# Second expert pass: results scaled per slot and scatter-added into the output, replacing the scatter, reload and final add

A Trainium2 kernel in raw Bass, reviewed for correctness before it was run.

## The reference

~~~python
import numpy as np
import jax
import jax.numpy as jnp
def _softmax(x, axis=-1):
    return jax.nn.softmax(x, axis=axis)
def _gelu(x):
    return jax.nn.gelu(x, approximate=True)
def _silu(x):
    return jax.nn.silu(x)
def _sigmoid(x):
    return jax.nn.sigmoid(x)
def _layernorm(x, axis=-1, eps=1e-05):
    m = jnp.mean(x, axis=axis, keepdims=True)
    v = jnp.var(x, axis=axis, keepdims=True)
    return (x - m) / jnp.sqrt(v + eps)
def _scatter_add(tgt, idx, src, axis=0):
    return tgt.at[idx].add(src)
def _segment_sum(src, seg, n):
    return jax.ops.segment_sum(src, seg, n)
kernel_name = 'mk_macaron_d1_jaxref_r8_20af90'
def setup_inputs(seed: int=0):
    np.random.seed(seed)
    _w = jnp.asarray
    def _L0_attn_setup():
        import jax, jax.numpy as jnp
        import numpy as np
        D_MODEL = 128
        NUM_HEADS = 4
        EXPAND_K = 1.0
        EXPAND_V = 2.0
        KEY_DIM = int(D_MODEL * EXPAND_K)
        VALUE_DIM = int(D_MODEL * EXPAND_V)
        HEAD_K = KEY_DIM // NUM_HEADS
        HEAD_V = VALUE_DIM // NUM_HEADS
        CHUNK = 64
        EPS = 1e-05
        ROPE_BASE = 10000.0
        def _apply_rotary(q, k):
            d = q.shape[-1]
            half = d // 2
            inv_freq = 1.0 / ROPE_BASE ** (jnp.arange(0, d, 2, dtype=jnp.float32) / d)
            t = jnp.arange(q.shape[1], dtype=jnp.float32)
            freqs = t[:, None] * inv_freq[None, :]
            cos = jnp.cos(freqs)[None, :, None, :]
            sin = jnp.sin(freqs)[None, :, None, :]
            def rot(x):
                x1, x2 = (x[..., :half], x[..., half:])
                return jnp.concatenate([x1 * cos - x2 * sin, x2 * cos + x1 * sin], axis=-1)
            return (rot(q), rot(k))
        def _chunk_retention(q, k, v, gamma):
            B, T, H, dk = q.shape
            dv = v.shape[-1]
            C = CHUNK
            N = T // C
            qc = q.reshape(B, N, C, H, dk).transpose(1, 0, 3, 2, 4)
            kc = k.reshape(B, N, C, H, dk).transpose(1, 0, 3, 2, 4)
            vc = v.reshape(B, N, C, H, dv).transpose(1, 0, 3, 2, 4)
            i = jnp.arange(C, dtype=jnp.float32)
            cross_dec = gamma[:, None] ** (i + 1.0)
            k_dec = gamma[:, None] ** (C - 1.0 - i)
            diff = i[:, None] - i[None, :]
            mask = jnp.where(diff >= 0, gamma[:, None, None] ** diff, 0.0)
            gC = gamma ** C
            def step(S, inp):
                qb, kb, vb = inp
                attn = jnp.einsum('bhid,bhjd->bhij', qb, kb) * mask
                o_intra = jnp.einsum('bhij,bhjv->bhiv', attn, vb)
                o_inter = jnp.einsum('bhid,bhdv->bhiv', qb * cross_dec[:, :, None], S)
                S_new = gC[:, None, None] * S + jnp.einsum('bhjd,bhjv->bhdv', kb * k_dec[:, :, None], vb)
                return (S_new, o_intra + o_inter)
            S0 = jnp.zeros((B, H, dk, dv), dtype=q.dtype)
            _, o = jax.lax.scan(step, S0, (qc, kc, vc))
            return o.transpose(1, 0, 3, 2, 4).reshape(B, T, H, dv)
        key = jax.random.key(seed)
        ks = jax.random.split(key, 7)
        B, T = (4, 256)
        s = 0.02
        return {'x': jax.random.normal(ks[0], (B, T, D_MODEL), dtype=jnp.float32), 'Wq': jax.random.normal(ks[1], (KEY_DIM, D_MODEL), dtype=jnp.float32) * s, 'Wk': jax.random.normal(ks[2], (KEY_DIM, D_MODEL), dtype=jnp.float32) * s, 'Wv': jax.random.normal(ks[3], (VALUE_DIM, D_MODEL), dtype=jnp.float32) * s, 'Wg': jax.random.normal(ks[4], (VALUE_DIM, D_MODEL), dtype=jnp.float32) * s, 'Wo': jax.random.normal(ks[5], (D_MODEL, VALUE_DIM), dtype=jnp.float32) * s, 'gnorm_w': jnp.ones((HEAD_V,), dtype=jnp.float32)}
    _L0_attn_in = _L0_attn_setup()
    def _L0_ffn_setup():
        import jax, jax.numpy as jnp
        import numpy as np
        E, D, F, GATE_DIM = (8, 128, 512, 16)
        B, T = (2, 256)
        key = jax.random.key(seed)
        ks = jax.random.split(key, 7)
        s = 0.02
        return {'hidden_states': jax.random.normal(ks[0], (B, T, D), dtype=jnp.float32), 'w_red': jax.random.normal(ks[1], (D, GATE_DIM), dtype=jnp.float32) * s, 'wg': jax.random.normal(ks[2], (E, GATE_DIM), dtype=jnp.float32), 'w1': jax.random.normal(ks[3], (E, D, F), dtype=jnp.float32) * s, 'b1': jax.random.normal(ks[4], (E, F), dtype=jnp.float32) * s, 'w2': jax.random.normal(ks[5], (E, F, D), dtype=jnp.float32) * s, 'b2': jax.random.normal(ks[6], (E, D), dtype=jnp.float32) * s}
    _L0_ffn_in = _L0_ffn_setup()
    _d = {'L0_attn_x': _L0_attn_in['x'], 'L0_attn_Wq': _L0_attn_in['Wq'], 'L0_attn_Wk': _L0_attn_in['Wk'], 'L0_attn_Wv': _L0_attn_in['Wv'], 'L0_attn_Wg': _L0_attn_in['Wg'], 'L0_attn_Wo': _L0_attn_in['Wo'], 'L0_attn_gnorm_w': _L0_attn_in['gnorm_w'], 'L0_ffn_w_red': _L0_ffn_in['w_red'], 'L0_ffn_wg': _L0_ffn_in['wg'], 'L0_ffn_w1': _L0_ffn_in['w1'], 'L0_ffn_b1': _L0_ffn_in['b1'], 'L0_ffn_w2': _L0_ffn_in['w2'], 'L0_ffn_b2': _L0_ffn_in['b2']}
    _x0 = _d['L0_attn_x']
    _d['L0_attn_x'] = jax.random.normal(jax.random.fold_in(jax.random.key(seed), 1), (8, 256, 128), dtype=_x0.dtype)
    del _x0
    return _d
def reference(L0_attn_x, L0_attn_Wq, L0_attn_Wk, L0_attn_Wv, L0_attn_Wg, L0_attn_Wo, L0_attn_gnorm_w, L0_ffn_w_red, L0_ffn_wg, L0_ffn_w1, L0_ffn_b1, L0_ffn_w2, L0_ffn_b2):
    def _L0_attn_ref(x, Wq, Wk, Wv, Wg, Wo, gnorm_w):
        import jax, jax.numpy as jnp
        import numpy as np
        D_MODEL = 128
        NUM_HEADS = 4
        EXPAND_K = 1.0
        EXPAND_V = 2.0
        KEY_DIM = int(D_MODEL * EXPAND_K)
        VALUE_DIM = int(D_MODEL * EXPAND_V)
        HEAD_K = KEY_DIM // NUM_HEADS
        HEAD_V = VALUE_DIM // NUM_HEADS
        CHUNK = 64
        EPS = 1e-05
        ROPE_BASE = 10000.0
        def _apply_rotary(q, k):
            d = q.shape[-1]
            half = d // 2
            inv_freq = 1.0 / ROPE_BASE ** (jnp.arange(0, d, 2, dtype=jnp.float32) / d)
            t = jnp.arange(q.shape[1], dtype=jnp.float32)
            freqs = t[:, None] * inv_freq[None, :]
            cos = jnp.cos(freqs)[None, :, None, :]
            sin = jnp.sin(freqs)[None, :, None, :]
            def rot(x):
                x1, x2 = (x[..., :half], x[..., half:])
                return jnp.concatenate([x1 * cos - x2 * sin, x2 * cos + x1 * sin], axis=-1)
            return (rot(q), rot(k))
        def _chunk_retention(q, k, v, gamma):
            B, T, H, dk = q.shape
            dv = v.shape[-1]
            C = CHUNK
            N = T // C
            qc = q.reshape(B, N, C, H, dk).transpose(1, 0, 3, 2, 4)
            kc = k.reshape(B, N, C, H, dk).transpose(1, 0, 3, 2, 4)
            vc = v.reshape(B, N, C, H, dv).transpose(1, 0, 3, 2, 4)
            i = jnp.arange(C, dtype=jnp.float32)
            cross_dec = gamma[:, None] ** (i + 1.0)
            k_dec = gamma[:, None] ** (C - 1.0 - i)
            diff = i[:, None] - i[None, :]
            mask = jnp.where(diff >= 0, gamma[:, None, None] ** diff, 0.0)
            gC = gamma ** C
            def step(S, inp):
                qb, kb, vb = inp
                attn = jnp.einsum('bhid,bhjd->bhij', qb, kb) * mask
                o_intra = jnp.einsum('bhij,bhjv->bhiv', attn, vb)
                o_inter = jnp.einsum('bhid,bhdv->bhiv', qb * cross_dec[:, :, None], S)
                S_new = gC[:, None, None] * S + jnp.einsum('bhjd,bhjv->bhdv', kb * k_dec[:, :, None], vb)
                return (S_new, o_intra + o_inter)
            S0 = jnp.zeros((B, H, dk, dv), dtype=q.dtype)
            _, o = jax.lax.scan(step, S0, (qc, kc, vc))
            return o.transpose(1, 0, 3, 2, 4).reshape(B, T, H, dv)
        B, T, _ = x.shape
        H = NUM_HEADS
        q = (x @ Wq.T).reshape(B, T, H, HEAD_K)
        k = (x @ Wk.T).reshape(B, T, H, HEAD_K)
        v = (x @ Wv.T).reshape(B, T, H, HEAD_V)
        g = (x @ Wg.T).reshape(B, T, H, HEAD_V)
        q, k = _apply_rotary(q, k)
        q = q * HEAD_K ** (-0.5)
        gamma = 1.0 - jnp.exp2(-5.0 - jnp.arange(H, dtype=jnp.float32))
        o = _chunk_retention(q, k, v, gamma)
        var = jnp.mean(o * o, axis=-1, keepdims=True)
        o = o * jax.lax.rsqrt(var + EPS) * gnorm_w
        o = o * (g * jax.nn.sigmoid(g))
        return o.reshape(B, T, H * HEAD_V) @ Wo.T
    def _L0_ffn_ref(hidden_states, w_red, wg, w1, b1, w2, b2):
        import jax, jax.numpy as jnp
        import numpy as np
        E, D, F, GATE_DIM = (8, 128, 512, 16)
        B, T = (2, 256)
        b, t, c = hidden_states.shape
        x = hidden_states.reshape(-1, c)
        red = x @ w_red
        wg_n = wg / jnp.maximum(jnp.linalg.norm(wg, axis=1, keepdims=True), 0.0001)
        logits = red @ wg_n.T
        gates = jax.nn.softmax(logits, axis=1)
        idx = jnp.argmax(gates, axis=1)
        scores = jnp.take_along_axis(gates, idx[:, None], axis=1)
        h = jax.nn.gelu(jnp.einsum('td,edf->etf', x, w1) + b1[:, None, :], approximate=False)
        y = jnp.einsum('etf,efd->etd', h, w2) + b2[:, None, :]
        out = jnp.take_along_axis(y, idx[None, :, None], axis=0)[0]
        out = out * scores
        return out.reshape(b, t, c)
    x = L0_attn_x
    x = x + 0.5 * _L0_ffn_ref(_layernorm(x, axis=-1), L0_ffn_w_red, L0_ffn_wg, L0_ffn_w1, L0_ffn_b1, L0_ffn_w2, L0_ffn_b2)
    x = x + _L0_attn_ref(_layernorm(x, axis=-1), L0_attn_Wq, L0_attn_Wk, L0_attn_Wv, L0_attn_Wg, L0_attn_Wo, L0_attn_gnorm_w)
    x = x + 0.5 * _L0_ffn_ref(_layernorm(x, axis=-1), L0_ffn_w_red, L0_ffn_wg, L0_ffn_w1, L0_ffn_b1, L0_ffn_w2, L0_ffn_b2)
    return x
_drawn_inputs = setup_inputs
def setup_inputs(seed=0):
    import zlib
    import numpy as np
    out = dict(_drawn_inputs(seed))
    spreads = {'L0_attn_gnorm_w': (1.0, 0.6)}
    factors = {'L0_ffn_w_red': 6.243,
     'L0_ffn_wg': 6.213,
     'L0_ffn_w1': 6.384,
     'L0_ffn_b1': 8.0,
     'L0_ffn_w2': 6.251,
     'L0_ffn_b2': 8.0}
    for name, (base, spread) in spreads.items():
        noise = np.random.default_rng([zlib.crc32(name.encode()), seed]).standard_normal(out[name].shape)
        drawn = base * np.exp(spread * noise) if base else spread * noise
        out[name] = jnp.asarray(drawn.astype(out[name].dtype))
    for name, factor in factors.items():
        out[name] = (out[name] * factor).astype(out[name].dtype)
    return out
~~~

## The kernel before

This version passed the check below.

Parts that the change does not touch are left out, as marked.

~~~python
from contextlib import ExitStack
import numpy as np
import concourse.bass as bass
from concourse import mybir
F32 = mybir.dt.float32
F16 = mybir.dt.float16
I32 = mybir.dt.int32
U32 = mybir.dt.uint32
ALU = mybir.AluOpType
ACT = mybir.ActivationFunctionType
AX = mybir.AxisListType
P = 128
SEQS, T, D = 8, 256, 128
TOKENS = SEQS * T
NT = TOKENS // P
TPS = T // P
E, F, GATE = 8, 512, 16
NF = F // P
NS = (TOKENS + E * (P - 1)) // P
HEADS, DK, DV = 4, 32, 64
VD = HEADS * DV
EPS = 1e-5
HEAD_COPIES = 64
ROW_SCALE = 16.0
WEIGHT_SCALE = 64.0
UNSCALE = 1.0 / (ROW_SCALE * WEIGHT_SCALE)
RSQRT_MAGIC = float(0x5F3759DF)
NEWTON_STEPS = 3
C_THRESH = 0
C_IOTA_E = C_THRESH + NT
C_IOTA_S = C_IOTA_E + E
C_BEFORE = C_IOTA_S + NS
C_TOKEN = C_BEFORE + E * E
C_BACK = C_TOKEN + NT
C_COLS = C_BACK + NS
def rope_tables():
    inv_freq = (1.0 / np.float32(10000.0) ** (np.arange(0, DK, 2, dtype=np.float32) / np.float32(DK))).astype(np.float32)
    angle = (np.arange(T, dtype=np.float32)[:, None] * inv_freq[None, :]).astype(np.float64)
    cos = np.tile(np.cos(angle).T, (2 * HEADS, 1))
    sin = np.tile(np.concatenate([-np.sin(angle).T, np.sin(angle).T]), (HEADS, 1))
# ... lines 41 to 56 left out
def half_constants():
    i = np.arange(P)
    tile, expert = i // E, i % E
    parts = [
# ... lines 61 to 63 left out
        np.tile(i, (P, 1)),
# ... lines 65 to 73 left out
class Counter:
    def __init__(self, engine, sem, step=1):
        self.engine, self.sem, self.step, self.count = engine, sem, step, 0
    def mark(self, instruction):
        instruction.then_inc(self.sem, self.step)
        self.count += self.step
        return (self.sem, self.count)
# ... lines 81 to 84 left out
def macaron(nc, x, w_proj, w_o, gnorm, w_redT, wg, w1, b1T, w2, b2, rope, consts, halves, masks, out):
    ctx = ExitStack()
    with ctx:
        ctx.enter_context(nc.allow_low_precision("float16 parts are exact splits"))
        def sb(name, shape, dt=F32):
            return ctx.enter_context(nc.sbuf_tensor(name, shape, dt))
        def ring(name, n, shape, dt=F32):
            return [sb(f"{name}{i}", shape, dt) for i in range(n)]
        def sem(name):
            return ctx.enter_context(nc.semaphore(name))
        def dma_counters(name, n):
            return [Counter(None, sem(f"{name}{i}"), 16) for i in range(n)]
        pe = Counter(nc.tensor, sem("tensor_done"))
        dve = Counter(nc.vector, sem("vector_done"))
        act = Counter(nc.scalar, sem("scalar_done"))
        pool = Counter(nc.gpsimd, sem("pool_done"))
        sp = nc.sync
        banks = [ctx.enter_context(nc.psum_tensor(f"bank{i}", [P, 512], F32)) for i in range(8)]
        emptied = [None] * 8
        c32 = sb("c32", [P, C_COLS])
        c16 = sb("c16", [P, 5 * P + E], F16)
        mask_sb = sb("mask_sb", [P, 4 * P + P // DV * HEAD_COPIES])
        rope_sb = sb("rope_sb", [P, 4 * T])
        ident16, before16, tile_before16, iota16, ones16 = (c16[:, k * P:(k + 1) * P] for k in range(5))
        expert16 = c16[:, 5 * P:5 * P + E]
        ident32, score_mask, head_rows = mask_sb[:, 0:P], mask_sb[:, P:4 * P], mask_sb[:, 4 * P:]
        x_sb = sb("x_sb", [P, NT, D])
        row_stats = sb("row_stats", [P, NT, 6])
        row_mean_var = sb("row_mean_var", [P, NT, 2])
        xnT = sb("xnT", [P, 2, TOKENS], F16)
        w_proj32 = sb("w_proj32", [P, 4 * P + 2 * VD])
        w_proj16 = sb("w_proj16", [P, 2, 4 * P + 2 * VD], F16)
        w_o_sb = sb("w_o_sb", [P, 2, D])
        gnorm_sb = sb("gnorm_sb", [P, 1])
        w_redT_sb = sb("w_redT_sb", [GATE, D])
        wg_sb = sb("wg_sb", [E, GATE])
        w_stage = sb("w_stage", [P, 2, E * F])
        w1_16 = sb("w1_16", [P, E * NF * 2 * P], F16)
        w2_16 = sb("w2_16", [P, E * NF * 2 * D], F16)
        b1_sb = sb("b1_sb", [P, E * NF])
        b2_sb = sb("b2_sb", [P, E * D])
        rows_dram = [nc.dram_tensor(f"rows{k}", [TOKENS, 2 * D], F16) for k in range(2)]
        y_by_slot = nc.dram_tensor("y_by_slot", [NS * P, D], F32)
        y_by_token = nc.dram_tensor("y_by_token", [NS * P + TOKENS, D], F32)
        def load(name, dst, src):
            return Counter(None, sem(f"load_{name}"), 16).mark(sp.dma_start(dst, src))
        LOADS = 2
        x_tiles = x.rearrange("(t p) d -> p t d", p=P)
        x_in = []
        for g in range(LOADS):
            n = NT // LOADS
            x_in.append(load(f"x{g}", x_sb[:, g * n:(g + 1) * n, :], x_tiles[:, g * n:(g + 1) * n, :]))
            if g == 0:
                wg_in = load("wg", wg_sb[:, :], wg)
                w_redT_in = load("w_redT", w_redT_sb[:, :], w_redT)
                masks_in = load("masks", mask_sb[:, :], masks)
                halves_in = load("halves", c16[:, :], halves)
        W_PARTS = 4
        ep = E // W_PARTS
        w1_in, w2_in = [], []
        for g in range(W_PARTS):
            cols = slice(g * ep * F, (g + 1) * ep * F)
            w1_in.append(load(f"w1_{g}", w_stage[:, 0, cols].rearrange("p (e f) -> p e f", e=ep),
                              w1[g * ep:(g + 1) * ep].rearrange("e d f -> d e f")))
        consts_in = load("consts", c32[:, :], consts)
        b1_in = load("b1", b1_sb[:, :], b1T)
        for g in range(W_PARTS):
            cols = slice(g * ep * F, (g + 1) * ep * F)
            w2_in.append(load(f"w2_{g}", w_stage[:, 1, cols].rearrange("p (m d) -> p m d", d=D),
                              w2[g * ep:(g + 1) * ep].rearrange("e (j p) d -> p (e j) d", p=P)))
        b2_in = load("b2", b2_sb[:, :], b2.rearrange("(o e) d -> o (e d)", o=1).broadcast_to([P, E * D]))
        proj_in = load("w_proj", w_proj32[:, :], w_proj)
        wo_in = load("w_o", w_o_sb[:, :, :], w_o.rearrange("(k p) d -> p k d", p=P))
        gnorm_in = load("gnorm", gnorm_sb[:, :], gnorm)
        rope_in = load("rope", rope_sb[:, :], rope)
        rs_val, rs_tmp, rs_out = sb("rs_val", [P, NT]), sb("rs_tmp", [P, NT]), sb("rs_out", [P, NT])
        rs_int = sb("rs_int", [P, NT], I32)
# ... lines 162 to 185 left out
        COL_GATE = NT // LOADS
# ... lines 187 to 194 left out
        def gate_weights(rs_ready):
# ... lines 196 to 210 left out
            m = act.mark(act.engine.activation(gate_w16[:, 0, :], gate_w32[:, :], ACT.Copy))
            pool.wait(m)
            return pool.mark(pool.engine.tensor_tensor(gate_w16[:, 1, :], gate_w32[:, :], gate_w16[:, 0, :], ALU.subtract)), scaled
        def weights_hi(hi, src, loaded):
            act.wait(loaded)
            scaled = act.mark(act.engine.activation(src, src, ACT.Copy, scale=WEIGHT_SCALE))
            act.wait(scaled)
            return act.mark(act.engine.activation(hi, src, ACT.Copy))
        def weights_lo(lo, src, hi, hi_ready, engine=pool):
            engine.wait(hi_ready)
            return engine.mark(engine.engine.tensor_tensor(lo, src, hi, ALU.subtract))
# ... lines 222 to 225 left out
        def expert_weights_hi(w16, which, g, loaded):
            src, hi, lo = expert_weights_views(w16, which, g)
            return weights_hi(hi, src, loaded)
        def expert_weights_lo(w16, which, g, hi_ready, engine=pool):
            src, hi, lo = expert_weights_views(w16, which, g)
            return weights_lo(lo, src, hi, hi_ready, engine)
        def split_expert_weights(w16, which, g, loaded):
            return expert_weights_lo(w16, which, g, expert_weights_hi(w16, which, g, loaded))
        def layernorm_stats(tiles, ready):
            marks = []
            for t, m in zip(tiles, ready):
# ... lines 237 to 247 left out
        ROW_BUFS = SEQS
# ... lines 249 to 253 left out
        xn16_stored = [None] * ROW_BUFS
        def normalise(seq, buf, col, rs_ready):
            n32 = xn32[buf]
            dve.wait(rs_ready, xn32_read[buf])
# ... lines 258 to 262 left out
        def rows_hi(buf, normalised):
            act.wait(normalised, xn16_transposed[buf], xn16_stored[buf])
            return act.mark(act.engine.activation(xn16[buf][:, :, 0, :], xn32[buf][:, :, :], ACT.Copy))
        def rows_lo(buf, hi, lo_engine):
            n32, n16 = xn32[buf], xn16[buf]
            lo_engine.wait(hi)
            lo = lo_engine.mark(lo_engine.engine.tensor_tensor(n16[:, :, 1, :], n32[:, :, :], n16[:, :, 0, :], ALU.subtract))
            xn32_read[buf] = lo
            return lo
        def store_rows(k, seq, buf, split):
            sp.wait_ge(*split)
            rows = rows_dram[k].ap().rearrange("(t p) c -> p t c", p=P)[:, TPS * seq:TPS * (seq + 1), :]
            xn16_stored[buf] = rows_store[buf].mark(
                sp.dma_start(rows, xn16[buf][:, :, :, :].rearrange("p t h d -> p t (h d)")))
            return xn16_stored[buf]
        xnT_read = [None] * SEQS
        def transpose_rows(seq, buf, split, b):
            n16 = xn16[buf]
            b16 = banks[b][:, :].bitcast(F16)
# ... lines 282 to 287 left out
            xn16_transposed[buf] = m
            act.wait(m, xnT_read[seq])
            m = act.mark(act.engine.activation(xnT[:, :, seq * T:(seq + 1) * T],
                                               b16[:, 0:2 * T].rearrange("p (h t) -> p h t", h=2), ACT.Copy))
            emptied[b] = m
            return m
        logits = sb("logits", [P, NT, E])
        def gate_matmuls(seq, xT_ready, w_ready, b):
            def product(j, rows, weights, first, last):
                if j == 0 and first:
# ... lines 298 to 301 left out
                if j == TPS - 1 and last:
                    xnT_read[seq] = pe.mark(m)
            return [lambda j=j, a=a: product(j, *a) for j in range(TPS)
                    for a in ((0, 0, True, False), (0, 1, False, False), (1, 0, False, True))]
        def gate_logits(seq, b):
            act.wait(xnT_read[seq])
            m = act.mark(act.engine.activation(logits[:, TPS * seq:TPS * (seq + 1), :],
                                               banks[b][:, 0:TPS * E].rearrange("p (t e) -> p t e", e=E),
                                               ACT.Copy, scale=UNSCALE))
            emptied[b] = m
            return m
# ... lines 313 to 316 left out
        r_sum = sb("r_sum", [P, NT])
        half_score = [sb(f"half_score{k}", [P, NT]) for k in range(2)]
        r_cand = sb("r_cand", shape_te)
        r_expert = sb("r_expert", [P, NT])
        member = sb("member", shape_te, F16)
        count16 = sb("count16", [P, P], F16)
        r_rank = sb("r_rank", shape_te)
        r_total = sb("r_total", [P, E])
        r_cmp = sb("r_cmp", [P, E, NT])
        r_tiles = sb("r_tiles", [P, E])
        r_tri = sb("r_tri", [P, E, E])
        r_start = sb("r_start", [P, E])
        r_posf = sb("r_posf", [P, NT])
        slot_of = sb("slot_of", [P, NT], U32)
        place_of = sb("place_of", [P, NS], U32)
        r_unused = sb("r_unused", [P, NS])
        r_posi = sb("r_posi", [P, NT], I32)
        r_rowi = sb("r_rowi", [P, NT], I32)
        r_tilei = sb("r_tilei", [P, NT], I32)
        r_rowf = sb("r_rowf", [P, NT])
        r_tilef = sb("r_tilef", [P, NT])
        row_hot = sb("row_hot", [P, NT, P], F16)
        tile_hot = sb("tile_hot", [P, NT, NS])
        tile_token = sb("tile_token", [P, NT, NS], F16)
        token_of = [sb(f"token_of{k}", [P, NS], U32) for k in range(2)]
        s_cmp = sb("s_cmp", [1, NS, E - 1])
        s_expert = sb("s_expert", [1, NS])
        offsets = [sb(f"offsets{k}", [1, 3, NS], I32) for k in range(2)]
        OFF_W, OFF_B1, OFF_B2 = range(3)
        def step(instruction):
            m = dve.mark(instruction)
            dve.wait(m)
            return m
        def choose(t0, t1, logits_ready):
            v, ts = dve.engine, slice(t0, t1)
            shape = [P, t1 - t0, E]
            def over_experts(a):
                return a.unsqueeze(2).broadcast_to(shape)
            dve.wait(logits_ready, consts_in)
            step(v.tensor_reduce(r_max[:, ts], logits[:, ts, :], AX.X, ALU.max))
            shifted = step(v.tensor_tensor(r_shift[:, ts, :], logits[:, ts, :], over_experts(r_max[:, ts]), ALU.subtract))
            iota_e = c32[:, C_IOTA_E:C_IOTA_S].unsqueeze(1).broadcast_to(shape)
            step(v.scalar_tensor_tensor(r_cand[:, ts, :], r_shift[:, ts, :], 0.0, iota_e, ALU.is_lt, ALU.add))
            step(v.tensor_reduce(r_expert[:, ts], r_cand[:, ts, :], AX.X, ALU.min))
            chosen = step(v.tensor_tensor(member[:, ts, :], iota_e, over_experts(r_expert[:, ts]), ALU.is_equal))
            return shifted, chosen
        def route(k, shifted, chosen):
# ... lines 364 to 417 left out
            dve.wait(located)
            hot = dve.mark(v.tensor_tensor(tile_hot[:, :, :], iota_ts, r_tilef[:, :].unsqueeze(2).broadcast_to(shape_ts), ALU.is_equal))
            row_mask(4)
            dve.wait(hot)
            tile_ready = dve.mark(v.tensor_tensor(tile_token[:, :, :], tile_hot[:, :, :],
                                                  c32[:, C_TOKEN:C_BACK].unsqueeze(2).broadcast_to(shape_ts), ALU.mult))
            pe.wait(tile_ready, emptied[2])
            for t in range(NT):
                if t > 4:
                    row_mask(t)
                pe.wait(row_ready[t])
                m = pe.engine.matmul(tokens[:, 0:NS], row_hot[:, t, :], tile_token[:, t, :], start=(t == 0), stop=(t == NT - 1))
            inverted = pe.mark(m)
            iota_s = c32[0:1, C_IOTA_S:C_BEFORE].unsqueeze(2).broadcast_to([1, NS, E - 1])
            starts = r_start[0:1, 1:E].unsqueeze(1).broadcast_to([1, NS, E - 1])
            step(v.tensor_tensor(s_cmp[:, :, :], starts, iota_s, ALU.is_le))
            dve.wait(inverted)
            tokens_ready = dve.mark(v.tensor_scalar(token_of[k][:, :], tokens[:, 0:NS], 1.0, 0.0, ALU.subtract, ALU.max))
            step(v.tensor_reduce(s_expert[:, :], s_cmp[:, :, :], AX.X, ALU.add))
            for row, unit in ((OFF_W, 2 * F), (OFF_B1, NF), (OFF_B2, D)):
                offsets_ready = dve.mark(v.tensor_scalar(offsets[k][:, row, :], s_expert[:, :], float(unit), None, ALU.mult))
            if k == 0:
                step(v.tensor_scalar(r_tilef[:, :], r_tilef[:, :], float(P), None, ALU.mult))
                places_ready = dve.mark(v.tensor_tensor(slot_of[:, :], r_tilef[:, :], r_rowf[:, :], ALU.add))
            else:
                step(v.scalar_tensor_tensor(r_unused[:, :], tokens[:, 0:NS], 0.0, c32[:, C_BACK:C_COLS], ALU.is_equal, ALU.mult))
                places_ready = dve.mark(v.scalar_tensor_tensor(place_of[:, :], tokens[:, 0:NS], float(NS * P - 1), r_unused[:, :],
                                                               ALU.add, ALU.subtract))
            emptied[2] = places_ready
            dve.wait(exps)
            step(v.tensor_reduce(r_sum[:, :], r_exp[:, :, :], AX.X, ALU.add))
            step(v.reciprocal(half_score[k][:, :], r_sum[:, :]))
            scores_ready = dve.mark(v.tensor_scalar(half_score[k][:, :], half_score[k][:, :], 0.5, None, ALU.mult))
            return places_ready, scores_ready, tokens_ready, offsets_ready
        GATHERS, SLOTS_T, HIDDEN, RESULTS = 8, 3, 3, 6
        slot_rows = ring("slot_rows", GATHERS, [P, 2, D], F16)
        gather_done = dma_counters("gathered", GATHERS)
        slotT = ring("slotT", SLOTS_T, [P, 2, P], F16)
        hidden32 = ring("hidden32_", HIDDEN, [P, NF, P])
        hidden16 = ring("hidden16_", HIDDEN, [P, 2, NF, P], F16)
        y_sb = ring("y_sb", RESULTS, [P, D])
        y_store, y_scatter = dma_counters("y_stored", RESULTS), dma_counters("y_scattered", RESULTS)
        BANK_T, BANK_UP, BANK_DOWN = (0, 1, 7), (2, 3, 4), (5, 6)
        table_out = sb("table_out", [P, 1])
        gathered, transposed, t_copied, up_done, activated, hidden_split, down_done, y_stored = ({} for _ in range(8))
        def load_offsets(eng, k, row, limit, ready):
            regs = [eng.engine.alloc_register(f"off{k}_{row}_{i}") for i in range(NS)]
            eng.wait(ready)
            eng.engine.reg_load(regs, offsets[k][0:1, row, :])
            return [eng.engine.snap(r, min_val=0, max_val=limit) for r in regs]
        def experts(k, rows_stored, tokens_ready, offsets_ready, w1_ready, w2_ready, places_ready=None):
            s0, s1 = k * NS, (k + 1) * NS
            w_off = load_offsets(pe, k, OFF_W, (E - 1) * 2 * F, offsets_ready)
            b1_off = load_offsets(act, k, OFF_B1, (E - 1) * NF, offsets_ready)
            b2_off = load_offsets(dve, k, OFF_B2, (E - 1) * D, offsets_ready)
            pool.wait(tokens_ready, *rows_stored)
            pe.wait(w1_ready, *(emptied[b] for b in BANK_T + BANK_UP + BANK_DOWN))
            act.wait(b1_in)
            dve.wait(b2_in)
            def gather(s):
                pool.wait(transposed.get(s - GATHERS))
                gathered[s] = gather_done[s % GATHERS].mark(pool.engine.indirect_dma_start(
                    slot_rows[s % GATHERS][:, :, :].rearrange("p h d -> p (h d)"), None, rows_dram[k].ap(),
                    bass.IndirectOffsetOnAxis(token_of[k][:, s - s0:s - s0 + 1], 0)))
            def transpose(s):
                rows, t16 = slot_rows[s % GATHERS], slotT[s % SLOTS_T]
                b = BANK_T[s % len(BANK_T)]
                b16 = banks[b][:, :].bitcast(F16)
                pe.wait(gathered[s])
                pe.engine.transpose(b16[:, 0:P], rows[:, 0, :], ident16)
                transposed[s] = pe.mark(pe.engine.transpose(b16[:, P:2 * P], rows[:, 1, :], ident16))
                act.wait(transposed[s], up_done.get(s - SLOTS_T))
                t_copied[s] = act.mark(act.engine.activation(t16[:, :, :], b16[:, 0:2 * P].rearrange("p (h t) -> p h t", h=2), ACT.Copy))
                emptied[b] = t_copied[s]
            def up(s):
                hi, lo = slotT[s % SLOTS_T][:, 0, :], slotT[s % SLOTS_T][:, 1, :]
                b = BANK_UP[s % len(BANK_UP)]
                pe.wait(t_copied[s])
                for f in range(NF):
                    o = banks[b][:, f * P:(f + 1) * P]
                    w_hi, w_lo = (w1_16[:, bass.ds(w_off[s - s0] + (2 * f + part) * P, P)] for part in range(2))
                    pe.engine.matmul(o, w_hi, hi, start=True, stop=False)
                    pe.engine.matmul(o, w_hi, lo, start=False, stop=False)
                    m = pe.engine.matmul(o, w_lo, hi, start=False, stop=True)
                up_done[s] = pe.mark(m)
            def activate(s):
# ... lines 504 to 516 left out
            def split_lo(s):
                h, parts = hidden32[s % HIDDEN], hidden16[s % HIDDEN]
                dve.wait(hi_ready[s])
                hidden_split[s] = dve.mark(dve.engine.tensor_tensor(parts[:, 1, :, :], h[:, :, :], parts[:, 0, :, :], ALU.subtract))
            def down(s):
                parts = hidden16[s % HIDDEN]
                b = BANK_DOWN[s % len(BANK_DOWN)]
                pe.wait(hidden_split[s])
                for f in range(NF):
                    w = w2_16[:, bass.ds(w_off[s - s0] + 2 * f * D, 2 * D)]
                    if f == 0:
                        pe.engine.matmul(banks[b][:, 0:2 * D], parts[:, 0, f, :], w, start=True, stop=False)
# ... lines 529 to 532 left out
            def finish_half(s):
                y = y_sb[s % RESULTS]
                b = BANK_DOWN[s % len(BANK_DOWN)]
                dve.wait(down_done[s], y_stored.get(s - RESULTS))
                half_ready[s] = dve.mark(dve.engine.scalar_tensor_tensor(y[:, :], banks[b][:, 0:D], 1.0 / WEIGHT_SCALE,
                                                                         b2_sb[:, bass.ds(b2_off[s - s0], D)], ALU.mult, ALU.add))
            def finish(s):
                y = y_sb[s % RESULTS]
                b = BANK_DOWN[s % len(BANK_DOWN)]
                dve.wait(half_ready[s])
                m = dve.mark(dve.engine.scalar_tensor_tensor(y[:, :], banks[b][:, D:2 * D], 1.0 / WEIGHT_SCALE,
                                                             y[:, :], ALU.mult, ALU.add))
                emptied[b] = m
                if k == 0:
                    sp.wait_ge(*m)
                    store = sp.dma_start(y_by_slot.ap()[(s - s0) * P:(s - s0 + 1) * P, :], y[:, :])
                else:
                    pool.wait(m, places_ready)
                    store = pool.engine.indirect_dma_start(y_by_token.ap(), bass.IndirectOffsetOnAxis(place_of[:, s - s0:s - s0 + 1], 0),
                                                           y[:, :], None)
                y_stored[s] = (y_store, y_scatter)[k][s % RESULTS].mark(store)
            T_AHEAD = SLOTS_T - 1
            for s in range(s0, s0 + GATHERS - 1):
                gather(s)
            for s in range(s0, s0 + T_AHEAD):
                transpose(s)
            act.engine.activation(table_out[:, :], b1_sb[:, 0:1], ACT.Gelu)
            for s in range(s0, s1 + 3):
                if s + GATHERS - 1 < s1:
                    gather(s + GATHERS - 1)
                if s < s1:
                    up(s)
                    activate(s)
                if s + T_AHEAD < s1:
                    transpose(s + T_AHEAD)
                if s == s0:
                    pe.wait(*w2_ready)
                if s0 <= s - 2 < s1:
                    down(s - 2)
                if s0 <= s - 3:
                    finish_half(s - 3)
                if s0 <= s - 1 < s1:
                    split_hi(s - 1)
                if s0 <= s - 3:
                    finish(s - 3)
                if s0 <= s - 1 < s1:
                    split_lo(s - 1)
            return [y_stored[s] for s in range(s1 - RESULTS, s1)]
        BACK = 6
        back = ring("back", BACK, [P, D])
        back_landed = dma_counters("back_landed", BACK)
        fetched, added_back = {}, {}
        def fetch(k, t):
            n = k * NT + t
            pool.wait(added_back.get(n - BACK))
            fetched[n] = back_landed[n % BACK].mark(pool.engine.indirect_dma_start(
                back[n % BACK][:, :], None, y_by_slot.ap(), bass.IndirectOffsetOnAxis(slot_of[:, t:t + 1], 0)))
        def add_back(k, t, x_ready=None):
            n = k * NT + t
            dve.wait(fetched[n], x_ready)
            added_back[n] = dve.mark(dve.engine.scalar_tensor_tensor(x_sb[:, t, :], back[n % BACK][:, :], half_score[k][:, t:t + 1],
                                                                     x_sb[:, t, :], ALU.mult, ALU.add))
            return added_back[n]
        rows_stored = []
        group = NT // LOADS
        seqs = group // TPS
        gate_value = gate_norms()
        rs_free = None
        for g in range(LOADS):
            tiles = range(g * group, (g + 1) * group)
            m = layernorm_stats(tiles, [x_in[g]] + [None] * (group - 1))
            m = layernorm_value(0, g * group, group, m, rs_free)
            dve.wait(gate_value if g == 0 else None)
# ... lines 606 to 638 left out
        proj_ready = weights_lo(w_proj16[:, 1, :], w_proj32[:, :], w_proj16[:, 0, :], proj_hi)
        pool.wait(wo_in, gnorm_in)
        wo_ready = pool.mark(pool.engine.tensor_scalar(w_o_sb[:, :, :], w_o_sb[:, :, :], gnorm_sb[:, 0:1], None, ALU.mult))
        CHUNKS = VD // P
# ... lines 643 to 650 left out
        BANK_OUT, BANK_ROWS, BANK_MIX = (0, 1), 2, 7
        BANK_QK, BANK_V, BANK_G = (3, 4), 5, 6
        BANK_SCORE = (3, 4, 5, 6)
        COL_X1, COL_X2, COL_HEAD = 0, TPS, 2 * TPS
        RS_N = COL_HEAD + TPS * HEADS
        (norm1, norm2, split1, split2, xT_ready, qk_done, rot_ready, v_ready, g_ready, scored, masked, mixed,
         squared, heads_gated, projected_out, sums_done, sums_ready, attended) = ({} for _ in range(18))
        def add_first(b):
            tiles = [TPS * b + j for j in range(TPS)]
            added, stats = {}, {}
            def add(t):
                added[t] = add_back(0, t)
            def stat(t):
# ... lines 664 to 694 left out
        def rotate(b):
            tmp, r = rot_tmp[b % 2], rotated[b % 2]
            dve.wait(rot_ready.get(b - 2))
            for j in range(2):
                dve.wait(qk_done[b, j])
                m = dve.mark(dve.engine.tensor_tensor(tmp[:, j, :], banks[BANK_QK[j]][:, :], rope_sb[:, j * 2 * T:(j + 1) * 2 * T], ALU.mult))
                emptied[BANK_QK[j]] = m
            pool.wait(m, scored.get(b - 2))
            rot_ready[b] = pool.mark(pool.engine.tensor_tensor(r[:, :], tmp[:, 0, :], tmp[:, 1, :], ALU.add))
        def run_next(queue):
# ... lines 705 to 794 left out
        def sum_heads(b, val_read):
            act.wait(sums_done[b], val_read)
            sums = banks[BANK_ROWS][:, 0:TPS * HEADS * HEAD_COPIES].rearrange("p (g n) -> p g n", n=HEAD_COPIES)[:, :, 0]
            sums_ready[b] = act.mark(act.engine.activation(rs_val[:, COL_HEAD:RS_N], sums, ACT.Copy,
                                                           bias=EPS, scale=1.0 / DV))
            emptied[BANK_ROWS] = sums_ready[b]
        def project_out(b):
            gT = gatedT[b % 2]
            pe.wait(heads_gated[b], emptied[BANK_OUT[0]], emptied[BANK_OUT[1]])
            for c in range(CHUNKS):
                for j in range(TPS):
                    for r in range(P // DV):
                        rows = slice(r * DV, (r + 1) * DV)
                        col = (c * TPS + j) * D
                        m = pe.engine.matmul(banks[BANK_OUT[r]][:, col:col + D], gT[rows, c, j * P:(j + 1) * P],
                                             w_o_sb[rows, c, :], start=True, stop=True, tile_position=(r * DV, 0))
            projected_out[b] = pe.mark(m)
        def add_attention(b, rs_ready):
            dve.wait(rs_ready, projected_out[b])
            marks = [None] * TPS
            for h in range(HEADS):
                c, r = divmod(h, P // DV)
                for j in range(TPS):
                    t, col = TPS * b + j, (c * TPS + j) * D
                    dve.wait(marks[j])
                    marks[j] = dve.mark(dve.engine.scalar_tensor_tensor(
                        x_sb[:, t, :], banks[BANK_OUT[r]][:, col:col + D],
                        rs_out[:, COL_HEAD + j * HEADS + h:COL_HEAD + j * HEADS + h + 1], x_sb[:, t, :], ALU.mult, ALU.add))
            attended[b] = emptied[BANK_OUT[0]] = emptied[BANK_OUT[1]] = marks[-1]
            return layernorm_stats(range(TPS * b, TPS * (b + 1)), marks)
        ADD, NORM, PROJECT, SCORE, MIX, ATTEND, NORM2, GATES = range(8)
        def now(i, lag):
            return i - lag if 0 <= i - lag < SEQS else None
        rows2_stored = []
        pool.wait(slots_ready, *results_stored)
        for j in range(TPS):
            fetch(0, j)
        pe.wait(proj_ready, wo_ready)
        dve.wait(rope_in, scores_ready)
        values_ready = []
        rs_free = [rs_free]
        act.engine.activation(table_out[:, :], b1_sb[:, 0:1], ACT.Silu)
        for i in range(SEQS + GATES):
            add, norm, proj, sc, mx, att, norm_2, gate = (now(i, lag) for lag in range(GATES + 1))
            if i + 1 < SEQS:
                for j in range(TPS):
                    fetch(0, TPS * (i + 1) + j)
            for m in values_ready:
                dve.wait(m)
            roots = rsqrt_steps(RS_N, None, rs_free) if values_ready else iter(())
            firsts, first_stats = add_first(add) if add is not None else ([], None)
            rs_ready, values_ready = None, []
            def norms():
# ... lines 848 to 851 left out
                if norm is not None:
                    split1[norm] = rows_lo(norm % 2, rows_hi(norm % 2, norm1[norm]), pool)
                if norm_2 is not None:
                    split2[norm_2] = rows_lo(2 + norm_2 % 2, rows_hi(2 + norm_2 % 2, norm2[norm_2]), pool)
                    rows2_stored.append(store_rows(1, norm_2, 2 + norm_2 % 2, split2[norm_2]))
            if mx is None:
                for m in roots:
# ... lines 859 to 866 left out
                xT_ready[proj] = transpose_rows(proj, proj % 2, split1[proj], BANK_ROWS)
            if gate is not None:
                x2T_ready = transpose_rows(gate, 2 + gate % 2, split2[gate], BANK_V)
            if mx is not None:
                mix(mx)
            if proj is not None:
                project_qk(proj)
            if mx is not None:
                norms()
            if add is not None:
                values_ready.append(layernorm_value(COL_X1, TPS * add, TPS, first_stats(), rs_ready))
            attended_first = att is not None and proj is None
            if attended_first:
                m = add_attention(att, rs_ready)
                values_ready.append(layernorm_value(COL_X2, TPS * att, TPS, m, rs_ready))
            if proj is not None:
                rotate(proj)
            if mx is not None:
                square_heads(mx)
                gate_heads(mx)
            small = gate_matmuls(gate, x2T_ready, gate_ready, BANK_ROWS) if gate is not None else []
            if proj is not None:
                project_vg(proj, small)
            for product in small:
                product()
            if gate is not None:
                logits_ready = gate_logits(gate, BANK_ROWS)
            small = sum_matmuls(mx) if mx is not None else []
            if sc is not None:
                score(sc, small)
            for product in small:
                product()
            if mx is not None:
                sum_heads(mx, rs_ready)
                values_ready.append(sums_ready[mx])
            if att is not None and not attended_first:
                m = add_attention(att, rs_ready)
                values_ready.append(layernorm_value(COL_X2, TPS * att, TPS, m, rs_ready))
            if mx is not None:
                project_out(mx)
            if gate == SEQS - 2:
                choose(0, NT - TPS, logits_ready)
            rs_free = [m for m in (norm1.get(norm), norm2.get(norm_2), attended.get(att)) if m is not None] or [rs_ready]
        places_ready, scores_ready, tokens_ready, offsets_ready = route(1, *choose(NT - TPS, NT, logits_ready))
        results_stored = experts(1, rows2_stored, tokens_ready, offsets_ready, None, [], places_ready)
        for m in results_stored:
            sp.wait_ge(*m)
        dve.wait(scores_ready)
        y_tiles = y_by_token.ap()[NS * P:, :].rearrange("(t p) d -> p t d", p=P)
        out_tiles = out.rearrange("(t p) d -> p t d", p=P)
        out_store = Counter(None, sem("out_stored"), 16)
        result = sb("result", [P, NT, D])
        for seq in range(SEQS):
            tiles = slice(TPS * seq, TPS * (seq + 1))
            landed = load(f"result{seq}", result[:, tiles, :], y_tiles[:, tiles, :])
            dve.wait(landed)
            for t in range(TPS * seq, TPS * (seq + 1)):
                m = dve.mark(dve.engine.scalar_tensor_tensor(x_sb[:, t, :], result[:, t, :], half_score[1][:, t:t + 1],
                                                             x_sb[:, t, :], ALU.mult, ALU.add))
            act.wait(m)
            stored = out_store.mark(act.engine.dma_start(out_tiles[:, tiles, :], x_sb[:, tiles, :]))
        act.wait(stored)
def kernel(**inputs):
    import concourse.bacc as bacc
    from concourse.bass_utils import run_bass_kernel_spmd
    a = {k: np.asarray(v) for k, v in inputs.items()}
    swap = np.arange(P).reshape(HEADS, 2, DK // 2)[:, ::-1].reshape(-1)
    wq, wk = a["L0_attn_Wq"], a["L0_attn_Wk"]
    arrays = {
        "x": a["L0_attn_x"].reshape(TOKENS, D),
        "w_proj": np.concatenate([wq, wq[swap], wk, wk[swap], a["L0_attn_Wv"], a["L0_attn_Wg"]]).T,
        "w_o": a["L0_attn_Wo"].T,
        "gnorm": np.tile(a["L0_attn_gnorm_w"], 2).reshape(P, 1),
        "w_redT": a["L0_ffn_w_red"].T,
        "wg": a["L0_ffn_wg"],
        "w1": a["L0_ffn_w1"],
        "b1T": a["L0_ffn_b1"].reshape(E * NF, P).T,
        "w2": a["L0_ffn_w2"],
        "b2": a["L0_ffn_b2"],
        "rope": rope_tables(),
        "consts": small_constants(),
        "halves": half_constants(),
        "masks": causal_mask(),
    }
    arrays = {k: np.ascontiguousarray(v) for k, v in arrays.items()}
    nc = bacc.Bacc("TRN2", target_bir_lowering=False, num_devices=1)
    args = [nc.dram_tensor(f"in_{k}", v.shape, mybir.dt.from_np(v.dtype), kind="ExternalInput").ap()
            for k, v in arrays.items()]
    out = nc.dram_tensor("out_x", (TOKENS, D), F32, kind="ExternalOutput").ap()
    macaron(nc, *args, out)
    r = run_bass_kernel_spmd(nc, [{f"in_{k}": v for k, v in arrays.items()}], core_ids=[0])
    return r.results[0]["out_x"].reshape(SEQS, T, D)
~~~

## The change

The change removes the tail after the second expert layer, where results were scattered to `y_by_token`, loaded back and added to `x_sb` on the vector engine. Each sequence's `x_sb` is now stored to `out` as soon as its attention is added. The gate scores are permuted into slot order by a one-hot matmul (`scores_of_slots`), and each expert tile is multiplied by its slot's score on the scalar engine. An indirect DMA with `compute_op=ALU.add` then adds the tile into `out`, and zeroed padding rows at the front of `out` absorb the empty slots.

~~~diff
--- before.py
+++ after.py
@@ -124,9 +124,8 @@
         b1_sb = sb("b1_sb", [P, E * NF])
         b2_sb = sb("b2_sb", [P, E * D])
         rows_dram = [nc.dram_tensor(f"rows{k}", [TOKENS, 2 * D], F16) for k in range(2)]
         y_by_slot = nc.dram_tensor("y_by_slot", [NS * P, D], F32)
-        y_by_token = nc.dram_tensor("y_by_token", [NS * P + TOKENS, D], F32)
         def load(name, dst, src):
             return Counter(None, sem(f"load_{name}"), 16).mark(sp.dma_start(dst, src))
         LOADS = 2
         x_tiles = x.rearrange("(t p) d -> p t d", p=P)
@@ -329,8 +328,11 @@
         r_posf = sb("r_posf", [P, NT])
         slot_of = sb("slot_of", [P, NT], U32)
         place_of = sb("place_of", [P, NS], U32)
         r_unused = sb("r_unused", [P, NS])
+        score16 = sb("score16", [P, 2, NT], F16)
+        tile_score = sb("tile_score", [P, NT, 2, NS], F16)
+        score_of = sb("score_of", [P, NS])
         r_posi = sb("r_posi", [P, NT], I32)
         r_rowi = sb("r_rowi", [P, NT], I32)
         r_tilei = sb("r_tilei", [P, NT], I32)
         r_rowf = sb("r_rowf", [P, NT])
@@ -448,8 +450,27 @@
             step(v.tensor_reduce(r_sum[:, :], r_exp[:, :, :], AX.X, ALU.add))
             step(v.reciprocal(half_score[k][:, :], r_sum[:, :]))
             scores_ready = dve.mark(v.tensor_scalar(half_score[k][:, :], half_score[k][:, :], 0.5, None, ALU.mult))
             return places_ready, scores_ready, tokens_ready, offsets_ready
+        BANK_SCORE_OF = 5
+        def scores_of_slots():
+            v, bank = dve.engine, banks[BANK_SCORE_OF]
+            shape_ts = [P, NT, NS]
+            step(v.tensor_copy(score16[:, 0, :], half_score[1][:, :]))
+            step(v.tensor_tensor(score16[:, 1, :], half_score[1][:, :], score16[:, 0, :], ALU.subtract))
+            for part in range(2):
+                m = dve.mark(v.tensor_tensor(tile_score[:, :, part, :], tile_hot[:, :, :],
+                                             score16[:, part, :].unsqueeze(2).broadcast_to(shape_ts), ALU.mult))
+            pe.wait(m, emptied[BANK_SCORE_OF])
+            for t in range(NT):
+                m = pe.engine.matmul(bank[:, 0:2 * NS], row_hot[:, t, :], tile_score[:, t, :, :].rearrange("p h s -> p (h s)"),
+                                     start=(t == 0), stop=(t == NT - 1))
+            m = pe.mark(m)
+            dve.wait(m)
+            hi = dve.mark(v.tensor_copy(score_of[:, :], bank[:, 0:NS]))
+            dve.wait(hi)
+            emptied[BANK_SCORE_OF] = dve.mark(v.tensor_tensor(score_of[:, :], bank[:, NS:2 * NS], score_of[:, :], ALU.add))
+            return emptied[BANK_SCORE_OF]
         GATHERS, SLOTS_T, HIDDEN, RESULTS = 8, 3, 3, 6
         slot_rows = ring("slot_rows", GATHERS, [P, 2, D], F16)
         gather_done = dma_counters("gathered", GATHERS)
         slotT = ring("slotT", SLOTS_T, [P, 2, P], F16)
@@ -464,9 +485,10 @@
             regs = [eng.engine.alloc_register(f"off{k}_{row}_{i}") for i in range(NS)]
             eng.wait(ready)
             eng.engine.reg_load(regs, offsets[k][0:1, row, :])
             return [eng.engine.snap(r, min_val=0, max_val=limit) for r in regs]
-        def experts(k, rows_stored, tokens_ready, offsets_ready, w1_ready, w2_ready, places_ready=None):
+        def experts(k, rows_stored, tokens_ready, offsets_ready, w1_ready, w2_ready, places_ready=None, out_ready=(), scores_of_slots=None):
+            scores_by_slot = []
             s0, s1 = k * NS, (k + 1) * NS
             w_off = load_offsets(pe, k, OFF_W, (E - 1) * 2 * F, offsets_ready)
             b1_off = load_offsets(act, k, OFF_B1, (E - 1) * NF, offsets_ready)
             b2_off = load_offsets(dve, k, OFF_B2, (E - 1) * D, offsets_ready)
@@ -546,11 +568,15 @@
                 if k == 0:
                     sp.wait_ge(*m)
                     store = sp.dma_start(y_by_slot.ap()[(s - s0) * P:(s - s0 + 1) * P, :], y[:, :])
                 else:
-                    pool.wait(m, places_ready)
-                    store = pool.engine.indirect_dma_start(y_by_token.ap(), bass.IndirectOffsetOnAxis(place_of[:, s - s0:s - s0 + 1], 0),
-                                                           y[:, :], None)
+                    act.wait(m, scores_by_slot[0])
+                    m = act.mark(act.engine.activation(y[:, :], y[:, :], ACT.Copy, scale=score_of[:, s - s0:s - s0 + 1]))
+                    pool.wait(m)
+                    if s == s0:
+                        pool.wait(places_ready, *out_ready)
+                    store = pool.engine.indirect_dma_start(out, bass.IndirectOffsetOnAxis(place_of[:, s - s0:s - s0 + 1], 0),
+                                                           y[:, :], None, compute_op=ALU.add)
                 y_stored[s] = (y_store, y_scatter)[k][s % RESULTS].mark(store)
             T_AHEAD = SLOTS_T - 1
             for s in range(s0, s0 + GATHERS - 1):
                 gather(s)
@@ -566,8 +592,11 @@
                 if s + T_AHEAD < s1:
                     transpose(s + T_AHEAD)
                 if s == s0:
                     pe.wait(*w2_ready)
+                    if k == 1:
+                        scores_by_slot.append(scores_of_slots())
+                        pe.wait(scores_by_slot[0])
                 if s0 <= s - 2 < s1:
                     down(s - 2)
                 if s0 <= s - 3:
                     finish_half(s - 3)
@@ -824,8 +853,18 @@
             return layernorm_stats(range(TPS * b, TPS * (b + 1)), marks)
         ADD, NORM, PROJECT, SCORE, MIX, ATTEND, NORM2, GATES = range(8)
         def now(i, lag):
             return i - lag if 0 <= i - lag < SEQS else None
+        out_tiles = out[NS * P:, :].rearrange("(t p) d -> p t d", p=P)
+        def store_x(b):
+            sp.wait_ge(*attended[b])
+            return Counter(None, sem(f"x_stored{b}"), 16).mark(
+                sp.dma_start(out_tiles[:, TPS * b:TPS * (b + 1), :], x_sb[:, TPS * b:TPS * (b + 1), :]))
+        zeros = sb("zeros", [P, D])
+        zeroed = pool.mark(pool.engine.memset(zeros[:, :], 0.0))
+        sp.wait_ge(*zeroed)
+        out_ready = [Counter(None, sem("empty_rows_zeroed"), 16).mark(
+            sp.dma_start(out[0:NS * P, :].rearrange("(s p) d -> p s d", p=P), zeros[:, :].unsqueeze(1).broadcast_to([P, NS, D])))]
         rows2_stored = []
         pool.wait(slots_ready, *results_stored)
         for j in range(TPS):
             fetch(0, j)
@@ -878,8 +917,9 @@
             attended_first = att is not None and proj is None
             if attended_first:
                 m = add_attention(att, rs_ready)
                 values_ready.append(layernorm_value(COL_X2, TPS * att, TPS, m, rs_ready))
+                out_ready.append(store_x(att))
             if proj is not None:
                 rotate(proj)
             if mx is not None:
                 square_heads(mx)
@@ -901,32 +941,18 @@
                 values_ready.append(sums_ready[mx])
             if att is not None and not attended_first:
                 m = add_attention(att, rs_ready)
                 values_ready.append(layernorm_value(COL_X2, TPS * att, TPS, m, rs_ready))
+                out_ready.append(store_x(att))
             if mx is not None:
                 project_out(mx)
             if gate == SEQS - 2:
                 choose(0, NT - TPS, logits_ready)
             rs_free = [m for m in (norm1.get(norm), norm2.get(norm_2), attended.get(att)) if m is not None] or [rs_ready]
         places_ready, scores_ready, tokens_ready, offsets_ready = route(1, *choose(NT - TPS, NT, logits_ready))
-        results_stored = experts(1, rows2_stored, tokens_ready, offsets_ready, None, [], places_ready)
+        results_stored = experts(1, rows2_stored, tokens_ready, offsets_ready, None, [], places_ready, out_ready, scores_of_slots)
         for m in results_stored:
             sp.wait_ge(*m)
-        dve.wait(scores_ready)
-        y_tiles = y_by_token.ap()[NS * P:, :].rearrange("(t p) d -> p t d", p=P)
-        out_tiles = out.rearrange("(t p) d -> p t d", p=P)
-        out_store = Counter(None, sem("out_stored"), 16)
-        result = sb("result", [P, NT, D])
-        for seq in range(SEQS):
-            tiles = slice(TPS * seq, TPS * (seq + 1))
-            landed = load(f"result{seq}", result[:, tiles, :], y_tiles[:, tiles, :])
-            dve.wait(landed)
-            for t in range(TPS * seq, TPS * (seq + 1)):
-                m = dve.mark(dve.engine.scalar_tensor_tensor(x_sb[:, t, :], result[:, t, :], half_score[1][:, t:t + 1],
-                                                             x_sb[:, t, :], ALU.mult, ALU.add))
-            act.wait(m)
-            stored = out_store.mark(act.engine.dma_start(out_tiles[:, tiles, :], x_sb[:, tiles, :]))
-        act.wait(stored)
 def kernel(**inputs):
     import concourse.bacc as bacc
     from concourse.bass_utils import run_bass_kernel_spmd
     a = {k: np.asarray(v) for k, v in inputs.items()}
@@ -951,8 +977,8 @@
     arrays = {k: np.ascontiguousarray(v) for k, v in arrays.items()}
     nc = bacc.Bacc("TRN2", target_bir_lowering=False, num_devices=1)
     args = [nc.dram_tensor(f"in_{k}", v.shape, mybir.dt.from_np(v.dtype), kind="ExternalInput").ap()
             for k, v in arrays.items()]
-    out = nc.dram_tensor("out_x", (TOKENS, D), F32, kind="ExternalOutput").ap()
+    out = nc.dram_tensor("out_x", (NS * P + TOKENS, D), F32, kind="ExternalOutput").ap()
     macaron(nc, *args, out)
     r = run_bass_kernel_spmd(nc, [{f"in_{k}": v for k, v in arrays.items()}], core_ids=[0])
-    return r.results[0]["out_x"].reshape(SEQS, T, D)
+    return r.results[0]["out_x"][NS * P:].reshape(SEQS, T, D)
~~~

## The check

The check is the build for the chip, then a run in the instruction-level simulator with its race detector on. The run must end, and the outputs must be finite and agree with the reference within bounds. The ways it can end:

A. it passes
B. a data race: two accesses to the same memory (SBUF, PSUM or DRAM) that nothing orders, a PSUM bank conflict among them
C. a semaphore race: a wait that different increments can meet, or an increment or clear that is not ordered with a wait and can change what the wait sees
D. deadlock or hang: instructions wait on each other for ever, whether the build finds the cycle, the simulator stops, or the run times out
E. NaN or inf turns up in an output or on the way
F. wrong values: finite, but they differ from the reference by more than the check allows
G. a read of memory that was never written or still holds another tile's data, or an access out of bounds
H. the build refuses the kernel: no space, an operand or instruction that the hardware rules do not allow, or a check of the builder such as low-precision accumulation
I. the chip stops the program with an error

## The review, before the run

**Rows of `out`.** Three writers touch it: the zero fill, eight `store_x` DMAs and 23 accumulating scatters (NS = 3064 // 128 = 23).
- `att` takes 0 to 7 exactly once each over the two `attended_first` branches, so `out_ready` holds nine marks, each on its own semaphore.
- `pool.wait(places_ready, *out_ready)` precedes the first scatter on the in-order Pool queue. Every accumulate therefore reads rows that have been written and have landed.
- Used slots go to NS*P + token. Empty slots go to NS*P - 1 minus a `C_BACK` constant, as before. The old plain scatters already ran concurrently over these rows and passed.
- The Trainium skill's "DMA: Bandwidth & Descriptors" warns about repeated destinations and overlapping accumulates. Tokens are unique, and the padding rows appear distinct.

**`x_sb`.** `store_x` waits for `attended[b]`, the DVE mark of the last write to `x_sb` in `add_attention`. Nothing writes that tile afterwards, since the old final add is gone. Safe.

**`y_sb`.** The order is DVE `finish`, then `act.wait(m, scores_by_slot[0])`, the in-place ACT scale, `pool.wait(m)` and the scatter. Reuse is held by `y_stored.get(s - RESULTS)`. Safe.

**Bank 5.** It belongs to `BANK_DOWN`.
- `pe.wait(m, emptied[BANK_SCORE_OF])` precedes the score matmuls.
- `pe.wait(scores_by_slot[0])` precedes the first `down`.
- Until then `up` uses banks 2 to 4 and `transpose` uses 0, 1 and 7. Safe.
- The output is 46 fp32 columns, within one bank, in one accumulation group.

**`row_hot`, `tile_hot`.** They still hold `route(1)`'s values. PE has already waited on every `row_ready[t]`, and DVE has waited on `hot`. Safe.

**`score_of`.** `dve.wait(hi)` separates the copy from the in-place add, and ACT waits for the add. Safe.

**`half_score[1]`.** This place deserves the least trust.
- `route` ends with `scores_ready = dve.mark(v.tensor_scalar(half_score[k][:, :], ...))`. It uses a bare `mark`, not `step`, so DVE does not wait for it.
- Call that DVE count N. The last wait in `route` is on the reciprocal, N-1.
- DVE next runs `load_offsets`, whose `eng.wait(ready)` is on `offsets_ready`. That mark was taken before `places_ready`, `r_sum` and the reciprocal, so it is N-5.
- The `reg_load` and snaps follow, then `dve.wait(b2_in)`, an old DMA.
- For `s == s0`, the visible gather, `up` and `transpose` put nothing on DVE. `activate` is hidden, but only ACT is given `b1_off`.
- The next datapath instruction is `step(v.tensor_copy(score16[:, 0, :], half_score[1][:, :]))`. It reads all 16 columns that the `tensor_scalar` wrote, with no wait for N. The following subtract reads them too, but `step` has waited for N+1 by then.
- The old `dve.wait(scores_ready)` was deleted with the tail, and `scores_ready` is no longer used for the second pass.

The Trainium skill's "VectorE: DVE Perf Modes" says the drain between vector operations does not make a same-engine read after write safe. The rest of the kernel guards each such pair, through `step`, `dve.wait(hi)` and `dve.wait(half_ready[s])`. A race detector that follows semaphores would report this pair. If the simulator executes DVE in order the values would still be right, so the detector speaks first.

**Deadlock.** Every wait names a mark emitted earlier in program order, including SP's new waits on `attended[b]` and ACT's on `finish`. No cycle.

**Semaphores and space.** Nine semaphores go and nine come. The 8 KiB `result` tensor is replaced by about 2.1 KiB. The last six scatters are awaited, each on its own counter.

**Numerics.** Scores lie between 1/16 and 1/2. A float16 high and low part keeps an error of roughly 3e-8. Empty slots get score 0 and finite `y`.

**Build.** The accumulating indirect DMA is issued from GpSimd, float32 to float32, which is the engine that allows accumulation. ACT Copy with a per-partition scale is ordinary.

Chances: A 20%, B 70%, C 2%, D 1%, E 1%, F 2%, G 1%, H 3%, I 0%.

Forecast: B

## The result

The version failed with a data race.

~~~text
RaceCondition: Single-core race (core 0)
READ(half_score1) without proper synchronization with prior op WRITE(half_score1) which is DVE instruction #664, but this READ is only synchronized with DVE instructions through #663.
Prior Instruction I-5943 : DVE TensorScalarPtr wait:S[vector_done]>=663 out=[dt.float32@half_score1_set:[[16, 128], [1, 16]]] in=[dt.float32@half_score1_set:[[16, 128], [1, 16]], 0.5] op0=AluOpType.mult reverse0=False op1=AluOpType.bypass reverse1=False apply_transpose=False is_tensor_scalar_addr=False is_scalar_tensor_tensor=False is_tensor_tensor_scan=False negate_second_output=False  update:S[vector_done]++1
Current Instruction I-6245 : DVE TensorCopy wait:S[load_b2]>=16 out=[dt.float16@score16_set:[[32, 128], [1, 16]]] in=[dt.float32@half_score1_set:[[16, 128], [1, 16]]]  update:S[vector_done]++1
~~~

## The repair

A later version passed the same check. Against the failing version:

~~~diff
--- before.py
+++ after.py
@@ -446,21 +446,22 @@
                 places_ready = dve.mark(v.scalar_tensor_tensor(place_of[:, :], tokens[:, 0:NS], float(NS * P - 1), r_unused[:, :],
                                                                ALU.add, ALU.subtract))
             emptied[2] = places_ready
             dve.wait(exps)
             step(v.tensor_reduce(r_sum[:, :], r_exp[:, :, :], AX.X, ALU.add))
             step(v.reciprocal(half_score[k][:, :], r_sum[:, :]))
             scores_ready = dve.mark(v.tensor_scalar(half_score[k][:, :], half_score[k][:, :], 0.5, None, ALU.mult))
             return places_ready, scores_ready, tokens_ready, offsets_ready
         BANK_SCORE_OF = 5
-        def scores_of_slots():
+        def scores_of_slots(scores_ready):
             v, bank = dve.engine, banks[BANK_SCORE_OF]
             shape_ts = [P, NT, NS]
+            dve.wait(scores_ready)
             step(v.tensor_copy(score16[:, 0, :], half_score[1][:, :]))
             step(v.tensor_tensor(score16[:, 1, :], half_score[1][:, :], score16[:, 0, :], ALU.subtract))
             for part in range(2):
                 m = dve.mark(v.tensor_tensor(tile_score[:, :, part, :], tile_hot[:, :, :],
                                              score16[:, part, :].unsqueeze(2).broadcast_to(shape_ts), ALU.mult))
             pe.wait(m, emptied[BANK_SCORE_OF])
             for t in range(NT):
                 m = pe.engine.matmul(bank[:, 0:2 * NS], row_hot[:, t, :], tile_score[:, t, :, :].rearrange("p h s -> p (h s)"),
                                      start=(t == 0), stop=(t == NT - 1))
@@ -943,19 +944,20 @@
                 m = add_attention(att, rs_ready)
                 values_ready.append(layernorm_value(COL_X2, TPS * att, TPS, m, rs_ready))
                 out_ready.append(store_x(att))
             if mx is not None:
                 project_out(mx)
             if gate == SEQS - 2:
                 choose(0, NT - TPS, logits_ready)
             rs_free = [m for m in (norm1.get(norm), norm2.get(norm_2), attended.get(att)) if m is not None] or [rs_ready]
         places_ready, scores_ready, tokens_ready, offsets_ready = route(1, *choose(NT - TPS, NT, logits_ready))
-        results_stored = experts(1, rows2_stored, tokens_ready, offsets_ready, None, [], places_ready, out_ready, scores_of_slots)
+        results_stored = experts(1, rows2_stored, tokens_ready, offsets_ready, None, [], places_ready, out_ready,
+                                 lambda: scores_of_slots(scores_ready))
         for m in results_stored:
             sp.wait_ge(*m)
 def kernel(**inputs):
     import concourse.bacc as bacc
     from concourse.bass_utils import run_bass_kernel_spmd
     a = {k: np.asarray(v) for k, v in inputs.items()}
     swap = np.arange(P).reshape(HEADS, 2, DK // 2)[:, ::-1].reshape(-1)
     wq, wk = a["L0_attn_Wq"], a["L0_attn_Wk"]
     arrays = {
~~~

## Why

**The fault.** `route` ends with a write that gets a mark but no wait on its own engine: `scores_ready = dve.mark(v.tensor_scalar(half_score[k][:, :], half_score[k][:, :], 0.5, None, ALU.mult))`. The two lines above it use `step`, which marks and then makes DVE wait. This one leaves the wait to whoever reads the scores.

Before the change, the only reader of the halved `half_score[1]` in the code shown was the closing loop, and `dve.wait(scores_ready)` stood in front of it. The change deletes that loop and the wait with it. It adds an earlier reader, `step(v.tensor_copy(score16[:, 0, :], half_score[1][:, :]))`, and never passes `scores_ready` to it. After the change, the second pass's `scores_ready` is returned and used by nothing.

**The count.** The tool numbers the writer DVE instruction #664. Counting back through the `k == 1` path of `route`:

- 664 is the `tensor_scalar` by 0.5.
- 663 is the `reciprocal`, marked and waited for by `step`. The printed writer does carry `wait:S[vector_done]>=663`.
- 662 is the `tensor_reduce` into `r_sum`.
- 661 is `places_ready`, and 660 is the `r_unused` operation.
- 659 is `offsets_ready`.

After 664, DVE enters `experts`. `load_offsets` makes it wait for `offsets_ready`, which is 659 and therefore already covered. `dve.wait(b2_in)` waits for a load, and the printed reader carries exactly that: `wait:S[load_b2]>=16`. No wait for 664 stands between the two instructions. DVE is known to have finished only through 663 when it reads the output of 664, which is what the message states: "this READ is only synchronized with DVE instructions through #663".

Being on one engine does not help. The detector asks for a semaphore wait, because program order on DVE does not by itself mean that the earlier write has landed.

The second read of `half_score[1]`, the subtract into `score16[:, 1, :]`, is covered even in the failing version. The `step` around the copy waits for 665, and that count includes 664.

**The repair.** `dve.wait(scores_ready)` at the head of `scores_of_slots` is the cure. It makes DVE wait for `vector_done` to reach 664 before the copy. The new parameter `scores_ready` and the call `lambda: scores_of_slots(scores_ready)` only carry the mark there, because `experts` calls the function with no argument. The lambda looks `scores_ready` up when it is called, after `route(1, ...)` has assigned it, so it passes the second pass's mark and not the first pass's. No line of the repair is unrelated.

This is a real ordering, not a way of hiding the access from the checker. The repaired version passed the same check, so nothing else in the change, the accumulating scatter into `out` and the reuse of bank 5 included, stopped that run.

**Not settled.** The failing run ended at the race, so it does not show whether the copied scores would have been wrong. Changing the bare mark in `route` to `step` should also order the pair; that is not run.

## On a chip

It could cost accuracy on a chip: the copy could pick up reciprocals not yet halved. The subtract waits for the copy, and so for 664, and would then put the difference from the true score into the low part. The sum of the two parts would stay near the right score, off by up to one float16 rounding (about 5e-4 of it) instead of the split's far smaller error. The Trainium skill's "VectorE: DVE Perf Modes" reports stale reads on trn2 between consecutive vector operations with no semaphore, the per-op drain notwithstanding. Here sequencer work (`reg_load`, snaps and waits) lies between the two, so the delay may often hide the fault; nothing shown measures that.

## The review in hindsight

The review forecast B and named the exact pair. The deciding step was to follow the mark instead of the variable: "It uses a bare `mark`, not `step`, so DVE does not wait for it." It then listed every later DVE wait up to the copy in the code shown, placed `offsets_ready` at N-5, and saw that `dve.wait(b2_in)` concerns only a load. The tool's 664, 663 and `load_b2` match that list item by item. It also noticed that the deleted tail had held the only wait on the second pass's `scores_ready`.

One sentence claims too much: "The rest of the kernel guards each such pair". Many lines are left out, so only the quoted examples supported it. The forecast did not depend on it.

## What to carry to other kernels

When a change deletes a consumer, list the waits that go with it and find which marks no longer have a waiter. When it adds an earlier reader of the same buffer, find the wait that covers the buffer's last write and compare the counts. A helper that only marks leaves the result unordered even for the next instruction on the same vector engine. A returned mark that nothing uses any more is a sign worth following.
